# A change to a kernel

A Trainium2 kernel in raw Bass for eight cores. Each change is traced through the code before it is run; then its result is given, and at the end why.

## The inputs

From the reference program:

~~~python
kernel_name = 'mk_prb_d1_jaxref_1024_67bb10'
def setup_inputs(seed: int = 0):
    np.random.seed(seed)
    _w = jnp.asarray
    def _L0_attn_setup():
        import jax, jax.numpy as jnp
        import numpy as np
        DIM = 1024
        HEADS = 16
        HEAD_DIM = 64
        WINDOW = 64
        key = jax.random.key(seed)
        ks = jax.random.split(key, 9)
        s = lambda fan_in: 1.0 / np.sqrt(fan_in)
        x = jax.random.normal(ks[0], (2, 2048, DIM), dtype=jnp.float32)
        W1 = jax.random.uniform(ks[1], (DIM, DIM), jnp.float32, -s(DIM), s(DIM))
        b1 = jax.random.uniform(ks[2], (DIM,), jnp.float32, -s(DIM), s(DIM))
        W2 = jax.random.uniform(ks[3], (DIM, DIM), jnp.float32, -s(DIM), s(DIM))
        b2 = jax.random.uniform(ks[4], (DIM,), jnp.float32, -s(DIM), s(DIM))
        Wg = jax.random.uniform(ks[5], (3 * HEADS * HEAD_DIM, DIM), jnp.float32, -s(DIM), s(DIM))
        bg = jax.random.uniform(ks[6], (3 * HEADS * HEAD_DIM,), jnp.float32, -s(DIM), s(DIM))
        Wo = jax.random.uniform(ks[7], (DIM, HEADS * HEAD_DIM), jnp.float32, -s(HEADS * HEAD_DIM), s(HEADS * HEAD_DIM))
        bo = jax.random.uniform(ks[8], (DIM,), jnp.float32, -s(HEADS * HEAD_DIM), s(HEADS * HEAD_DIM))
        return {'x': x, 'W1': W1, 'b1': b1, 'W2': W2, 'b2': b2, 'Wg': Wg, 'bg': bg, 'Wo': Wo, 'bo': bo}
    _L0_attn_in = _L0_attn_setup()
    def _L0_ffn_setup():
        import jax, jax.numpy as jnp
        import numpy as np
        B, S, D, E, H, K = (4, 2048, 1024, 8, 4096, 2)
        EPS = 1e-06
        def _ln(x, scale, bias):
            m = jnp.mean(x, axis=-1, keepdims=True)
            v = jnp.mean(jnp.square(x - m), axis=-1, keepdims=True)
            return (x - m) * jax.lax.rsqrt(v + EPS) * scale + bias
        key = jax.random.key(seed)
        ks = jax.random.split(key, 4)
        s1 = 1.0 / np.sqrt(D)
        s2 = 1.0 / np.sqrt(H)
        return {'x': jax.random.normal(ks[0], (B, S, D), jnp.float32), 'router_ln_scale': jnp.ones((D,), jnp.float32), 'router_ln_bias': jnp.zeros((D,), jnp.float32), 'router_w': jax.random.normal(ks[1], (E, D), jnp.float32) * s1, 'router_b': jnp.zeros((E,), jnp.float32), 'expert_ln_scale': jnp.ones((E, D), jnp.float32), 'expert_ln_bias': jnp.zeros((E, D), jnp.float32), 'w1': jax.random.normal(ks[2], (E, H, D), jnp.float32) * s1, 'b1': jnp.zeros((E, H), jnp.float32), 'w2': jax.random.normal(ks[3], (E, D, H), jnp.float32) * s2, 'b2': jnp.zeros((E, D), jnp.float32)}
    _L0_ffn_in = _L0_ffn_setup()
    _d = {
        "L0_attn_x": _L0_attn_in["x"],
        "L0_attn_W1": _L0_attn_in["W1"],
        "L0_attn_b1": _L0_attn_in["b1"],
        "L0_attn_W2": _L0_attn_in["W2"],
        "L0_attn_b2": _L0_attn_in["b2"],
        "L0_attn_Wg": _L0_attn_in["Wg"],
        "L0_attn_bg": _L0_attn_in["bg"],
        "L0_attn_Wo": _L0_attn_in["Wo"],
        "L0_attn_bo": _L0_attn_in["bo"],
        "L0_ffn_router_ln_scale": _L0_ffn_in["router_ln_scale"],
        "L0_ffn_router_ln_bias": _L0_ffn_in["router_ln_bias"],
        "L0_ffn_router_w": _L0_ffn_in["router_w"],
        "L0_ffn_router_b": _L0_ffn_in["router_b"],
        "L0_ffn_expert_ln_scale": _L0_ffn_in["expert_ln_scale"],
        "L0_ffn_expert_ln_bias": _L0_ffn_in["expert_ln_bias"],
        "L0_ffn_w1": _L0_ffn_in["w1"],
        "L0_ffn_b1": _L0_ffn_in["b1"],
        "L0_ffn_w2": _L0_ffn_in["w2"],
        "L0_ffn_b2": _L0_ffn_in["b2"],
    }
    _x0 = _d["L0_attn_x"]
    _d["L0_attn_x"] = jax.random.normal(jax.random.fold_in(jax.random.key(seed), 1), (8, 4096, 1024), dtype=_x0.dtype)
    del _x0
    return _d
~~~

## The kernel

This version passes the check below. Parts that the changes do not touch are left out, as marked.

~~~python
import itertools
import numpy as np
import ml_dtypes
import concourse.bass as bass
import concourse.mybir as mybir
from concourse.bass_utils import run_bass_kernel_spmd
F32 = mybir.dt.float32
BF16 = mybir.dt.bfloat16
I32 = mybir.dt.int32
AF = mybir.ActivationFunctionType
ALU = mybir.AluOpType
AX = mybir.AxisListType
D = 1024
T = 4096
NE = 8
HID = 4096
DC = D // 128
TT = T // 128
NPAIR = 8
IB = T // 512
NBB = T // 512
BLK = 256
NPAIRB, NSING = 32, 7
NUNIT = 2 * NPAIRB + NSING
NSLOT = NUNIT * 128
SEQ = [u for j in range(NPAIRB) for u in [(2 * j, 2 * j + 1)] + ([(2 * NPAIRB + j // 4,)] if j % 4 == 3 and j // 4 < NSING else [])]
NBLK = len(SEQ)
UPTO = [0] + list(itertools.accumulate(len(u) for u in SEQ))
PARITY = [sum(len(SEQ[a]) for a in range(b % 2, b + 1, 2)) for b in range(NBLK)]
NCNT = T // 128
FAR = 16384
SKIP = 1 << 20
CROWS = 8
NCONV = 8
CASTS = NE * 512 // CROWS
def steps_of(ib):
    d = 4 * ib
    side = [(d + 1, 0, 64, 448, (0, 128))]
    if d + 4 < TT:
        side.append((d + 4, 448, 448, 64, (0, 64)))
    diagonal = [[(d, 0, 0, 512, (64, 64))], side, [(d + 2, 0, 192, 320, (0, 128)), (d + 3, 320, 320, 192, (0, 128))]]
    out = [[(J, 0, 0, 512, None)] for J in range(d)]
    for place, step in zip((2, 4, 6) if ib == 1 else (2, 5, 8), diagonal):
        out.insert(place, step)
    return out
LEN = [len(steps_of(ib)) for ib in range(IB)]
PER = sum(LEN)
NSTEP = NPAIR * PER
LAG = 3
RING = 4
EVAC = 2
NGRP = 24
def all_steps():
    out = []
    for pr in range(NPAIR):
        for ib in range(IB):
            for i, pieces in enumerate(steps_of(ib)):
                out.append((pr, ib, i, i == LEN[ib] - 1, pieces))
    return out
NS_QK, NS_V, NS_EDGE = 216, 66, 1300
WO_FROM = 24
def filler():
# ... lines 63 to 65 left out
    for pr in range(NPAIR):
        last = pr == NPAIR - 1
        if last:
            cost, ends = [NS_QK] * (16 + 9 * 2 * (TT - 4)), [8, 16] + [16 + 9 * (i + 1) for i in range(2 * (TT - 4))]
        edges = [sum(LEN[:ib]) + LAG for ib in range(IB)]
        first, until = (WO_FROM, PER + LAG) if last else (LAG, PER - 4)
        edge = 0 if last else NS_EDGE
        rate = (sum(cost) - edge * len(edges)) / (until - first)
        budget, used, unit = 0.0, 0.0, 0
        for k in range(PER + (LAG if last else 0)):
            if first <= k < until:
                budget += rate
            if k in edges:
                budget += edge
            if k == until - 1:
                budget = float(sum(cost))
            begun = unit
            while unit < len(cost) and used + cost[unit] <= budget + 1e-6:
                used += cost[unit]
                unit += 1
            plan.append(unit - begun)
            done.append(NGRP * (pr + 1) + sum(e <= unit for e in ends))
        assert unit == len(cost)
    return plan, done
def expert_order():
    n = NBLK * 4
    order = [("first", 0)]
    for k in range(1, n):
        order += [("first", k), ("second", k - 1)]
    return order + [("second", n - 1)]
C_PRI, C_E, C_THR, C_CNT = 0, NE, 2 * NE, 3 * NE
C_BLK = C_CNT + NCNT
C_P = C_BLK + NBLK * NE
C_TOK = C_P + 1
C_Q = C_TOK + TT
C_END = C_Q + 4
def _const_f32():
    c = np.zeros((128, C_END), np.float32)
    p = np.arange(128)
    c[:, C_PRI:C_PRI + NE] = NE - np.arange(NE)
    c[:, C_E:C_E + NE] = np.arange(NE)
    c[:, C_THR:C_THR + 8] = [256 * NPAIRB + 128 * o for o in range(NSING)] + [FAR]
    c[:, C_CNT:C_CNT + NCNT] = 128 * np.arange(NCNT)
    c[:, C_BLK:C_BLK + NBLK * NE] = np.repeat([u[0] // 2 if len(u) == 2 else 4 * (u[0] - 2 * NPAIRB + 1) for u in SEQ], NE)
    c[:, C_P] = p
    c[:, C_TOK:C_TOK + TT] = np.arange(TT) * 128 + p[:, None]
    c[:, C_Q:C_Q + 4] = np.arange(4) * 128 + p[:, None]
    return c
def _const_bf16():
    k = np.arange(128)
    return np.concatenate([np.eye(128), (k[:, None] < k[None, :]), np.ones((128, 128))], 1).astype(ml_dtypes.bfloat16)
def build_nc():
    nc = bass.Bass("TRN2", target_bir_lowering=False)
    def dram(name, shape, dtype, kind):
        return nc.dram_tensor(name, shape, dtype, kind=kind).ap()
    x_h = dram("x", [T, D], F32, "ExternalInput")
    w1ta_h = dram("w1t_a", [D, D], F32, "ExternalInput")
    w2ta_h = dram("w2t_a", [D, D], F32, "ExternalInput")
    wgt_h = dram("wgt", [D, 3 * D], F32, "ExternalInput")
    wot_h = dram("wot", [D, D], F32, "ExternalInput")
# ... lines 126 to 133 left out
    nrm_h = dram("nrm_hbm", [T, D], BF16, "Internal")
    wbf_h = dram("wbf_hbm", [NE * 4 * 128, 16384], BF16, "Internal")
    slot_h = dram("slot_hbm", [NSLOT, 2], F32, "Internal")
    cbf_h = nc.inline_tensor(_const_bf16(), "const_bf16").ap()
    cf_h = nc.inline_tensor(_const_f32(), "const_f32").ap()
    sem = nc.alloc_semaphore
    s_cbf, s_cf, s_pp, s_rb, s_bgr = sem("s_cbf"), sem("s_cf"), sem("s_pp"), sem("s_rb"), sem("s_bgr")
# ... lines 141 to 146 left out
    s_yst = [sem("s_yst0"), sem("s_yst1")]
    s_conv = [sem(f"s_conv{i}") for i in range(NCONV)]
    s_dve, s_act, s_pool = sem("s_dve"), sem("s_act"), sem("s_pool")
    s_const, s_stat, s_rstd, s_xn, s_nrm = sem("s_const"), sem("s_stat"), sem("s_rstd"), sem("s_xn"), sem("s_nrm")
    s_tr, s_xev, s_rmm = sem("s_tr"), sem("s_xev"), sem("s_rmm")
    s_rws, s_brw, s_cb, s_cbs = sem("s_rws"), sem("s_brw"), sem("s_cb"), sem("s_cbs")
    s_mm1, s_a1, s_mm2, s_a2 = sem("s_mm1"), sem("s_a1"), sem("s_mm2"), sem("s_a2")
    s_lgt, s_hot, s_pfx, s_gap, s_gexp, s_pay, s_widx = (
        sem("s_lgt"), sem("s_hot"), sem("s_pfx"), sem("s_gap"), sem("s_gexp"), sem("s_pay"), sem("s_widx"))
    s_fill, s_fillst, s_scat, s_lists = sem("s_fill"), sem("s_fillst"), sem("s_scat"), sem("s_lists")
    s_onesv, s_grp, s_gev = sem("s_onesv"), sem("s_grp"), sem("s_gev")
    s_S, s_ex, s_mk, s_av = sem("s_S"), sem("s_ex"), sem("s_mk"), sem("s_av")
    s_U, s_un = sem("s_U"), sem("s_un")
    s_w = [sem(f"s_w{q}") for q in range(4)]
    s_xg = [sem("s_xg0"), sem("s_xg1")]
    s_ep = [sem(f"s_ep{i}") for i in range(4)]
    s_b2 = [sem("s_b20"), sem("s_b21")]
    s_yg, s_ysc = [sem("s_yg0"), sem("s_yg1")], [sem("s_ysc0"), sem("s_ysc1")]
    s_xtr, s_xe, s_m1, s_h, s_m2 = sem("s_xtr"), sem("s_xe"), sem("s_m1"), sem("s_h"), sem("s_m2")
    s_accb, s_acc = sem("s_accb"), sem("s_acc")
    top = [16512]
    def sb(name, shape, dtype):
        n = int(np.prod(shape[1:])) * (2 if dtype == BF16 else 4)
        t = nc.alloc_sbuf_tensor_at(name, shape, dtype, offset=top[0])
        top[0] += (n + 31) // 32 * 32
        return t
    cbf = sb("cbf", [128, 384], BF16)
    ident, upper, ones = cbf[:, 0:128], cbf[:, 128:256], cbf[:, 256:384]
    bgr = sb("bgr", [128, 24], F32)
    bgv = sb("bgv", [128, 8], BF16)
    widx = sb("widx", [128, NBLK, 4], I32)
    eidx = sb("eidx", [128, NBLK], I32)
    bidx = sb("bidx", [128, NBLK], I32)
    lists = sb("lists", [128, NUNIT, 2], F32)
    sloti = sb("sloti", [128, 2, TT], I32)
    pay = sb("pay", [128, 2, TT, 2], F32)
    fill = lists
    region0 = top[0]
    a2T = sb("a2T", [128, DC, T], BF16)
    region1 = top[0]
    w1ta = sb("w1ta", [128, DC, D], BF16)
    w2ta = sb("w2ta", [128, DC, D], BF16)
    a1bf = sb("a1bf", [128, DC, 512], BF16)
    xnst = sb("xnst", [128, 2, DC, 512], BF16)
    cf = sb("cf", [128, C_END], F32)
    pp = sb("pp", [128, 96], F32)
    b1a, b2a = pp[:, 0:8], pp[:, 8:16]
    rlns, rlnb, rwt = pp[:, 16:24], pp[:, 24:32], pp[:, 32:96]
    st = sb("st", [128, 4, 2, 6], F32)
    mv = sb("mv", [128, 4, 2], F32)
# ... lines 197 to 225 left out
    qT, kT, vaug = (qT0, qT1), (kT0, kT1), (vaug0, vaug1)
    top[0] = region2
    lg = sb("lg", [128, TT, NE], F32)
    rt = [sb(f"rt{i}", [128, TT, NE], F32) for i in range(4)]
    hot1 = sb("hot1", [128, TT, NE], F32)
    hot2 = sb("hot2", [128, TT, NE], F32)
    hotb = sb("hotb", [128, TT, NE], BF16)
    rm = sb("rm", [128, TT, 8], F32)
    ne = sb("ne", [128, 16, NE], F32)
    sg = sb("sg", [128, 16, 8], F32)
    cmpn = sb("cmpn", [128, NE, NCNT], F32)
    cmpf = sb("cmpf", [128, 8, 8], F32)
    cmps = sb("cmps", [128, 2 * TT, 8], F32)
    dlt = sb("dlt", [128, 9], F32)
    cmpb = sb("cmpb", [128, NBLK, NE], F32)
    eb = sb("eb", [128, NBLK], F32)
    same = sb("same", [128, NBLK], F32)
    widf = sb("widf", [128, NBLK, 4], F32)
    slotf = sb("slotf", [128, 2, TT], F32)
    assert top[0] <= region2 + 16384
    top[0] = region2 + 12288 + 16384
    wot_sb = sb("wot_sb", [128, DC, D], BF16)
    xr = sb("xr", [128, 2, D], F32)
    yt = sb("yt", [128, 2, D], F32)
    cvec2 = sb("cvec2", [1, D], BF16)
    bo_sb = yt[0:1, 0, :]
    assert top[0] <= region3
    top[0] = region0
    wq = [sb(f"wq{q}", [128, 16384], BF16) for q in range(4)]
    xg = sb("xg", [128, 2, 2, D], BF16)
    xeT = sb("xeT", [128, 2, DC, BLK], BF16)
    b2s = sb("b2s", [128, 2, D], F32)
    epar = sb("epar", [128, 4, 48], F32)
    assert top[0] <= region2 + 12288 + 16384
    top[0] = region2 + 12288 + 16384
    acc = sb("acc", [128, 2, 2, D], F32)
    top[0] = region3
    hT = sb("hT", [128, 2, 8, BLK], BF16)
    bank = nc.alloc_psum_tensor("bank", [128, 8, 512], F32)
    def bank_bf(b):
        return bank[:, b, :].bitcast(BF16)
# ... lines 267 to 270 left out
    order = expert_order()
    gate = lists[:, :, 1:2]
    def token(c):
        return bass.IndirectOffsetOnAxis(ap=lists[:, c, 0:1].bitcast(I32), axis=0)
    def sync_program(sy):
        sy.dma_start(pp[:], pp_h[:]).then_inc(s_pp, 16)
        for bb in range(2):
            sy.dma_start(xb[:, bb, :, :], x_h[bb * 512:(bb + 1) * 512, :].rearrange(
                "(t p) d -> p t d", p=128)).then_inc(s_x[bb], 16)
            if bb == 0:
                sy.dma_start(cbf[:], cbf_h[:]).then_inc(s_cbf, 16)
                sy.dma_start(bgr[:], bg_h[:]).then_inc(s_bgr, 16)
                sy.dma_start(cf[:], cf_h[:]).then_inc(s_cf, 16)
                sy.dma_start(rbb[:], rb_h.broadcast_to([128, NE])).then_inc(s_rb, 16)
        for bb in range(NBB):
            par = bb % 2
# ... lines 287 to 295 left out
        sy.wait_ge(s_fill, 1)
        sy.dma_start(slot_h.rearrange("(p c) k -> p c k", p=128), fill[:]).then_inc(s_fillst, 16)
        sy.wait_ge(s_scat, 16 * 2 * TT)
        sy.dma_start(lists[:], slot_h.rearrange("(c p) k -> p c k", p=128)).then_inc(s_lists, 16)
        sy.wait_ge(s_av, PER * (NPAIR - 1))
        sy.wait_ge(s_grp, NGRP * NPAIR)
        for t in range(2):
            sy.dma_start(xr[:, t, :], x_h[t * 128:(t + 1) * 128, :]).then_inc(s_xr[t], 16)
        for t in range(TT):
            par = t % 2
            sy.wait_ge(s_gev, NGRP * NPAIR + 2 + 2 * (t + 1))
            if t >= 2:
                sy.wait_ge(s_yst[par], 16 * (t // 2))
            sy.dma_start(y_h[t * 128:(t + 1) * 128, :], yt[:, par, :]).then_inc(s_yst[par], 16)
            if t + 2 < TT:
                sy.wait_ge(s_xr[par], 16 * (t // 2 + 1))
                sy.dma_start(xr[:, par, :], x_h[(t + 2) * 128:(t + 3) * 128, :]).then_inc(s_xr[par], 16)
        sy.wait_ge(s_yst[0], 16 * TT // 2)
        sy.wait_ge(s_yst[1], 16 * TT // 2)
    def gpsimd_program(g):
        n_pool = 0
        last_token, last_row = g.to_reg(T - 1), g.to_reg(NE * 512 - 1)
        def step(ins):
            nonlocal n_pool
            n_pool += 1
            ins.then_inc(s_pool, 1)
            g.wait_ge(s_pool, n_pool)
        def convert(i):
            if i >= NCONV:
                g.wait_ge(s_conv[i % NCONV], 16 * (i // NCONV))
            rows = slice(i * CROWS, (i + 1) * CROWS)
            g.dma_start(wbf_h[rows, :].rearrange("r (k n) -> (r k) n", n=1024),
                        wexp_h[rows, :].rearrange("r (k n) -> (r k) n", n=1024)).then_inc(s_conv[i % NCONV], 16)
        for half in range(2):
            cols = slice(half * 512, (half + 1) * 512)
            g.dma_start(w1ta[:, :, cols], w1ta_h[:, cols].rearrange("(c p) j -> p c j", p=128)).then_inc(s_mlpw1[half], 16)
        def projection_weights(pr, si):
            if pr:
                g.wait_ge(s_wg[si], 16 * pr)
            col = si * D + pr * 128
            g.dma_start(wgs[:, si, :, :], wgt_h[:, col:col + 128].rearrange(
                "(c p) n -> p c n", p=128)).then_inc(s_wg[si], 16)
        step(g.memset(mhalf[:], -0.5))
        n_conv = 0
        for bb in range(NBB):
            par = bb % 2
# ... lines 342 to 345 left out
            if bb >= 2:
                g.wait_ge(s_nrm, bb - 1)
            step(g.tensor_scalar(a, var, 1e-5, None, ALU.add))
            step(g.tensor_tensor(rs1, a, half, ALU.pow))
            step(g.tensor_tensor(a, var, rs1, ALU.mult))
            step(g.tensor_tensor(a, a, rs1, ALU.mult))
            step(g.tensor_scalar(a, a, 1e-6, None, ALU.add))
            step(g.tensor_tensor(rs2, a, half, ALU.pow))
            g.tensor_tensor(rr, rs1, rs2, ALU.mult).then_inc(s_rstd, 1)
            if bb == 0:
                g.dma_start(w2ta[:], w2ta_h.rearrange("(c p) j -> p c j", p=128)).then_inc(s_mlpw2, 16)
            if bb == 2:
                for si in range(3):
                    projection_weights(0, si)
            if bb >= 4:
                for _ in range(64 // CROWS):
                    convert(n_conv)
                    n_conv += 1
        n_scat = 0
        for pr in range(1, NPAIR):
            for si in range(3):
                g.wait_ge(s_grp, NGRP * (pr - 1) + 8 * (si + 1))
                projection_weights(pr, si)
                for i in range((3 if si or pr % 2 else 2) * 64 // CROWS):
                    convert(n_conv)
                    n_conv += 1
                    if i % (64 // CROWS) == 64 // CROWS - 1 and pr == 2 and n_scat < 2 * TT:
                        if n_scat == 0:
                            g.wait_ge(s_fillst, 16)
                            g.wait_ge(s_pay, 1)
                        for _ in range(8):
                            j, t = divmod(n_scat, TT)
                            n_scat += 1
                            g.indirect_dma_start(
                                out=slot_h[:],
                                out_offset=bass.IndirectOffsetOnAxis(ap=sloti[:, j, t:t + 1], axis=0),
                                in_=pay[:, j, t, :], in_offset=None).then_inc(s_scat, 16)
        g.wait_ge(s_S, PER * (NPAIR - 1))
        g.dma_start(wot_sb[:], wot_h.rearrange("(c p) d -> p c d", p=128)).then_inc(s_wot, 16)
        g.wait_ge(s_av, PER * (NPAIR - 1))
        g.dma_start(bo_sb, bo_h[:]).then_inc(s_bo, 16)
        for i in range(NCONV):
            g.wait_ge(s_conv[i], 16 * len(range(i, CASTS, NCONV)))
        g.wait_ge(s_lists, 16)
        g.wait_ge(s_widx, 1)
        def weights(b, q):
            if b:
                g.wait_ge(s_m2, 4 * (b - 1) + q + 1)
                g.wait_ge(s_w[q], 16 * b)
            g.indirect_dma_start(
                out=wq[q][:], out_offset=None, in_=wexp_h[:],
                in_offset=bass.IndirectOffsetOnAxis(ap=widx[:, b, q:q + 1], axis=0),
                bounds_check=last_row, oob_is_err=False).then_inc(s_w[q], 16)
        def rows_in(b):
            if b >= 2:
                g.wait_ge(s_xtr, 2 * (b - 1))
                g.wait_ge(s_xg[b % 2], 16 * PARITY[b - 2])
            for ts, unit in enumerate(SEQ[b]):
                g.indirect_dma_start(
                    out=xg[:, b % 2, ts, :], out_offset=None, in_=nrm_h[:], in_offset=token(unit),
                    bounds_check=last_token, oob_is_err=False).then_inc(s_xg[b % 2], 16)
            if b >= 4:
                g.wait_ge(s_h, 32 * (b - 3))
                g.wait_ge(s_ep[b % 4], 16 * (b // 4))
            g.indirect_dma_start(
                out=epar[:, b % 4, :], out_offset=None, in_=ep_h[:],
                in_offset=bass.IndirectOffsetOnAxis(ap=eidx[:, b:b + 1], axis=0)).then_inc(s_ep[b % 4], 16)
        def bias_in(b):
            if b >= 2:
                g.wait_ge(s_accb, UPTO[b - 1])
                g.wait_ge(s_b2[b % 2], 16 * (b // 2))
            g.indirect_dma_start(
                out=b2s[:, b % 2, :], out_offset=None, in_=b2f_h[:],
                in_offset=bass.IndirectOffsetOnAxis(ap=bidx[:, b:b + 1], axis=0)).then_inc(s_b2[b % 2], 16)
        def sums_in(b):
            for ts, unit in enumerate(SEQ[b]):
                g.indirect_dma_start(
                    out=acc[:, b % 2, ts, :], out_offset=None, in_=y_h[:], in_offset=token(unit),
                    bounds_check=last_token, oob_is_err=False).then_inc(s_yg[b % 2], 16)
        def sums_out(b):
            g.wait_ge(s_acc, 2 * UPTO[b + 1])
            for ts, unit in enumerate(SEQ[b]):
                g.indirect_dma_start(
                    out=y_h[:], out_offset=token(unit), in_=acc[:, b % 2, ts, :], in_offset=None,
                    bounds_check=last_token, oob_is_err=False).then_inc(s_ysc[b % 2], 16)
            g.wait_ge(s_ysc[b % 2], 16 * PARITY[b])
        g.wait_ge(s_grp, NGRP * NPAIR)
        weights(0, 0)
        weights(0, 1)
        g.wait_ge(s_av, NSTEP)
        rows_in(0)
        rows_in(1)
        bias_in(0)
        g.wait_ge(s_grp, n_groups)
        weights(0, 2)
        weights(0, 3)
        g.wait_ge(s_yst[0], 16 * TT // 2)
        g.wait_ge(s_yst[1], 16 * TT // 2)
        sums_in(0)
        for b in range(NBLK):
            if b + 1 < NBLK:
                bias_in(b + 1)
                for q in range(4):
                    weights(b + 1, q)
                    if q == 1 and b + 2 < NBLK:
                        rows_in(b + 2)
            sums_out(b)
            if b + 1 < NBLK:
                sums_in(b + 1)
    def tensor_program(t):
        t.wait_ge(s_brw, 1)
        t.matmul(bank[:, 7, 256:264], ones_f[:], brs[:], start=True, stop=True).then_inc(s_cb, 1)
        t.wait_ge(s_cbf, 16)
        def turn(bb):
            for i in range(4):
                tt = bb * 4 + i
                t.wait_ge(s_xn, tt + 1)
                if tt >= 2:
                    t.wait_ge(s_xev, tt - 1)
                for c in range(DC):
                    ins = t.transpose(bank_bf(tt % 2)[:, c * 128:(c + 1) * 128],
                                      xnbf[:, i, c * 128:(c + 1) * 128], ident)
                ins.then_inc(s_tr, 1)
# ... lines 469 to 479 left out
        for bb in range(NBB):
            for jc in range(DC):
                if bb == 0 and jc % 4 == 0:
                    t.wait_ge(s_mlpw1[jc // 4], 16)
                if bb == NBB - 1 and jc == 2:
                    t.wait_ge(s_xev, TT)
                    t.wait_ge(s_hot, 1)
# ... lines 487 to 510 left out
        def projection(pr):
            for i in range(NGRP):
                n = NGRP * pr + i
                si, g = divmod(i, 8)
                b = 6 + n % 2
                if g == 0:
                    t.wait_ge(s_wg[si], 16 * (pr + 1))
                if n >= 2:
                    t.wait_ge(s_gev, n - 1)
# ... lines 520 to 535 left out
        def output_projection():
# ... lines 537 to 546 left out
            for tt in range(TT):
                for dch in range(2):
# ... lines 549 to 556 left out
                    t.matmul(bank[:, b, :], ones[0:1, :], cvec2[0:1, dch * 512:(dch + 1) * 512],
                             start=False, stop=True).then_inc(s_grp, 1)
                    yield
        def scores(k):
            pr, ib, i, _, pieces = steps[k]
            if i == 0 and ib == 0:
                t.wait_ge(s_gev, NGRP * pr + 16)
            if k >= 2:
# ... lines 565 to 572 left out
        def values(k):
# ... lines 574 to 584 left out
            for h in range(2):
                for j, (J, c0, q0, n, _) in enumerate(pieces):
                    ins = t.matmul(bank[:, 4 + h, q0:q0 + n], vaug[pr % 2][:, J, h * 64:h * 64 + 128],
                                   pbuf[:, k % RING, h, c0:c0 + n], start=(i == 0),
                                   stop=(last and j == len(pieces) - 1))
            ins.then_inc(s_av, 1)
        t.wait_ge(s_hot, 1)
        for _ in projection(0):
            pass
        t.wait_ge(s_widx, 1)
        for k in range(NSTEP + LAG):
            if k < NSTEP:
                if k % PER == 0:
                    pr = k // PER
                    between = projection(pr + 1) if pr + 1 < NPAIR else output_projection()
                scores(k)
            for _ in range(plan[k]):
# ... lines 602 to 605 left out
        def turn_tokens(b, half):
            if b or half:
                t.wait_ge(s_xe, 2 * b + half)
            t.wait_ge(s_xg[b % 2], 16 * PARITY[b])
            for c in range(4):
                for ts in range(len(SEQ[b])):
                    kc = 4 * half + c
                    ins = t.transpose(bank_bf(3)[:, c * 256 + ts * 128:c * 256 + ts * 128 + 128],
                                      xg[:, b % 2, ts, kc * 128:(kc + 1) * 128], ident)
            ins.then_inc(s_xtr, 1)
        for _ in range(9 * 2 * 2):
            next(between)
        turn_tokens(0, 0)
        for _ in range(9 * 2):
            next(between)
        turn_tokens(0, 1)
        for _ in between:
            pass
        t.wait_ge(s_U, NPAIR * IB)
        t.wait_ge(s_gev, n_groups)
        for which, k in order:
            b, q = divmod(k, 4)
            nu = len(SEQ[b])
            if which == "first":
                t.wait_ge(s_w[q], 16 * (b + 1))
                if q == 0:
                    t.wait_ge(s_xe, 2 * (b + 1))
                for js in range(8):
                    m = (k * 8 + js) // 2
                    if js % 2 == 0 and m >= 3:
                        t.wait_ge(s_h, 2 * m - 4)
                    for kc in range(DC):
                        ins = t.matmul(bank[:, m % 3, (js % 2) * BLK:(js % 2) * BLK + 128 * nu],
                                       wq[q][:, kc * 1024 + js * 128:kc * 1024 + js * 128 + 128],
                                       xeT[:, b % 2, kc, 0:128 * nu], start=(kc == 0), stop=(kc == DC - 1))
                    ins.then_inc(s_m1, 1)
                if q in (1, 2) and b + 1 < NBLK:
                    turn_tokens(b + 1, q - 1)
            else:
                t.wait_ge(s_h, 8 * (k + 1))
                for ts in range(nu):
                    if q == 0 and b:
                        t.wait_ge(s_acc, 2 * UPTO[b - 1] + 2 * min(ts + 1, len(SEQ[b - 1])))
                    for js in range(8):
                        for dch in range(2):
                            ins = t.matmul(bank[:, 4 + 2 * ts + dch, :], hT[:, k % 2, js, ts * 128:(ts + 1) * 128],
                                           wq[q][:, 8192 + js * 1024 + dch * 512:8192 + js * 1024 + (dch + 1) * 512],
                                           start=(q == 0 and js == 0), stop=(q == 3 and js == 7))
                ins.then_inc(s_m2, 1)
    def scalar_program(sc):
        for bb in range(NBB):
            for jc in range(DC):
                if bb == 0 and jc == 0:
                    sc.wait_ge(s_pp, 16)
                sc.wait_ge(s_mm1, bb * DC + jc + 1)
                if jc == 0 and bb:
                    sc.wait_ge(s_mm2, DC * bb)
                sc.activation(a1bf[:, jc, :], bank[:, 2 + jc % 2, :], AF.Silu, bias=b1a[:, jc:jc + 1]).then_inc(s_a1, 1)
# ... lines 664 to 670 left out
        for k in range(NSTEP):
            n = sum(p[3] for p in steps[k][4])
            sc.wait_ge(s_S, k + 1)
            if k >= RING:
# ... lines 675 to 678 left out
        sc.wait_ge(s_un, NPAIR * IB)
        for k in range(4 * NBLK):
            b, q = divmod(k, 4)
            n_tok = 128 * len(SEQ[b])
            if q == 0:
                sc.wait_ge(s_ep[b % 4], 16 * (b // 4 + 1))
            for js in range(8):
                n = k * 8 + js
                if js % 2 == 0:
                    sc.wait_ge(s_m1, n + 2)
                if js == 0 and k >= 2:
                    sc.wait_ge(s_m2, k - 1)
                sc.activation(hT[:, k % 2, js, 0:n_tok], bank[:, (n // 2) % 3, (js % 2) * BLK:(js % 2) * BLK + n_tok],
                              AF.Gelu, bias=epar[:, b % 4, q * 8 + js:q * 8 + js + 1]).then_inc(s_h, 1)
    def vector_program(v):
        done = 0
        def step(ins):
            nonlocal done
            done += 1
            ins.then_inc(s_dve, 1)
            v.wait_ge(s_dve, done)
        v.memset(ones_f[:], 1.0)
        v.wait_ge(s_pp, 16)
        rw = rwt.rearrange("p (c e) -> p c e", e=NE)
        v.tensor_tensor(rws[:], rw, rlns.unsqueeze(2).broadcast_to([128, DC, NE]), ALU.mult).then_inc(s_rws, 1)
        step(v.tensor_tensor(brw[:], rw, rlnb.unsqueeze(2).broadcast_to([128, DC, NE]), ALU.mult))
        v.reduce_sum(brs[:].unsqueeze(2), brw[:].rearrange("p c e -> p e c"), axis=AX.X).then_inc(s_brw, 1)
        def statistics(bb):
            v.wait_ge(s_x[bb % 2], 16 * (bb // 2 + 1))
            for i in range(4):
                for h in range(2):
                    ins = v.bn_stats(st[:, i, h, :], xb[:, bb % 2, i, h * 512:(h + 1) * 512])
            step(ins)
            for i in range(4):
                ins = v.bn_aggr(mv[:, i, :], st[:, i, :, :].rearrange("p h s -> p (h s)"))
            ins.then_inc(s_stat, 1)
# ... lines 715 to 729 left out
        def columns(bb):
            for i in range(4):
                tt = bb * 4 + i
                v.wait_ge(s_tr, tt + 1)
                if i == 0 and bb >= 2:
                    v.wait_ge(s_mm1, DC * (bb - 1))
                    v.wait_ge(s_rmm, 4 * (bb - 1))
                v.tensor_copy(xnst[:, bb % 2, :, i * 128:(i + 1) * 128],
                              bank_bf(tt % 2).rearrange("p (c t) -> p c t", c=DC)).then_inc(s_xev, 1)
# ... lines 739 to 757 left out
        def first_of_the_largest(src, hot, col):
            step(v.reduce_max(rm[:, :, col:col + 1], src[:], axis=AX.X))
            step(v.tensor_tensor(rt[0][:], src[:], rm[:, :, col:col + 1].broadcast_to(all3), ALU.is_equal))
            step(v.tensor_tensor(rt[0][:], rt[0][:], pri, ALU.mult))
            step(v.reduce_max(rm[:, :, 2:3], rt[0][:], axis=AX.X))
            step(v.tensor_tensor(hot[:], rt[0][:], rm[:, :, 2:3].broadcast_to(all3), ALU.is_equal))
# ... lines 764 to 772 left out
        whole = bank[:, 0, 256:512].rearrange("p (t e) -> p t e", e=NE)
# ... lines 774 to 783 left out
        def running(dst, op, a, b):
            w = dst.shape[-1]
            chain = (dst, a, b, dst)
            for i, d in enumerate((1, 2, 4)):
                v.tensor_copy(chain[i + 1][:, 0:d], chain[i][:, 0:d])
                step(v.tensor_tensor(chain[i + 1][:, d:w], chain[i][:, d:w], chain[i][:, 0:w - d], op))
# ... lines 790 to 802 left out
        step(v.tensor_tensor(first_p, upto, prs, ALU.subtract))
        v.tensor_scalar(near, first_p, 256.0, None, ALU.mult)
        v.tensor_scalar(limit, prs, 256.0, None, ALU.mult)
        step(v.tensor_scalar(far, place, 128.0, float(FAR), ALU.mult, ALU.add))
        step(v.scalar_tensor_tensor(far, upto, -256.0, far, ALU.mult, ALU.add))
        n7 = NSING
# ... lines 809 to 815 left out
        step(v.tensor_tensor(rank, rank, free, ALU.subtract))
        step(v.tensor_tensor(cmpf[:, 0:n7, 0:n7], rank.unsqueeze(1).broadcast_to([128, n7, n7]),
                             iota[:, 0:n7].unsqueeze(2).broadcast_to([128, n7, n7]), ALU.is_equal))
        step(v.tensor_tensor(cmpf[:, 0:n7, 0:n7], cmpf[:, 0:n7, 0:n7],
                             where.unsqueeze(1).broadcast_to([128, n7, n7]), ALU.mult))
        v.memset(dlt[:, 0:1], 0.0)
        v.memset(dlt[:, 8:9], float((256 * NPAIRB - FAR) // 128))
        step(v.reduce_sum(moved.unsqueeze(2), cmpf[:, 0:n7, 0:n7], axis=AX.X))
        step(v.tensor_tensor(dlt[:, 1:8], moved, iota[:, 0:n7], ALU.subtract))
        step(v.tensor_tensor(sg[:, 10, :], dlt[:, 1:9], dlt[:, 0:8], ALU.subtract))
        step(v.tensor_scalar(sg[:, 11, :], sg[:, 10, :], 128.0, None, ALU.mult))
        step(v.tensor_tensor(rt[2][:], total[:], inside, ALU.add))
        step(v.tensor_tensor(rt[2][:], rt[2][:], whole, ALU.subtract))
        step(v.tensor_tensor(rt[3][:], rt[2][:], limit.unsqueeze(1).broadcast_to(all3), ALU.is_ge))
        step(v.tensor_tensor(rt[3][:], rt[3][:], far.unsqueeze(1).broadcast_to(all3), ALU.mult))
        step(v.tensor_tensor(rt[2][:], rt[2][:], near.unsqueeze(1).broadcast_to(all3), ALU.add))
        step(v.tensor_tensor(rt[2][:], rt[2][:], rt[3][:], ALU.add))
        for j, hot in enumerate((hot1, hot2)):
            step(v.tensor_tensor(rt[3][:], rt[2][:], hot[:], ALU.mult))
            step(v.reduce_sum(slotf[:, j, :].unsqueeze(2), rt[3][:], axis=AX.X))
        every = [128, 2 * TT, 8]
        slots = slotf[:].rearrange("p j t -> p (j t)")
        step(v.tensor_tensor(cmps[:], slots.unsqueeze(2).broadcast_to(every),
                             cf[:, C_THR:C_THR + 8].unsqueeze(1).broadcast_to(every), ALU.is_ge))
        step(v.tensor_tensor(cmps[:], cmps[:], sg[:, 11, :].unsqueeze(1).broadcast_to(every), ALU.mult))
        step(v.reduce_sum(lg[:, 0:8, :].rearrange("p t e -> p (t e)").unsqueeze(2), cmps[:], axis=AX.X))
        step(v.tensor_tensor(slots, slots, lg[:, 0:8, :].rearrange("p t e -> p (t e)"), ALU.add))
        step(v.tensor_copy(sloti[:], slotf[:]))
        step(v.tensor_tensor(cmpb[:], cf[:, C_BLK:C_BLK + NBLK * NE].rearrange("p (b e) -> p b e", e=NE),
                             upto.unsqueeze(1).broadcast_to([128, NBLK, NE]), ALU.is_ge))
        step(v.reduce_sum(eb[:].unsqueeze(2), cmpb[:], axis=AX.X))
        step(v.tensor_scalar(eb[:], eb[:], float(NE - 1), None, ALU.min))
        v.tensor_scalar(tmp, upto, 2.0, None, ALU.mult)
        step(v.tensor_scalar(gone, rank, float(2 * NPAIRB), None, ALU.add))
        step(v.tensor_tensor(cmpf[:, 0:n7, :], gone.unsqueeze(2).broadcast_to([128, n7, NE]),
                             tmp.unsqueeze(1).broadcast_to([128, n7, NE]), ALU.is_ge))
        step(v.reduce_sum(who.unsqueeze(2), cmpf[:, 0:n7, :], axis=AX.X))
        step(v.scalar_tensor_tensor(gone, who, float(NE) - 0.5, free, ALU.is_lt, ALU.mult))
        v.tensor_tensor(who, who, gone, ALU.mult)
        v.tensor_tensor(taken, taken, iota[:, 0:n7], ALU.mult)
        step(v.tensor_tensor(free, free, gone, ALU.subtract))
        step(v.tensor_tensor(who, who, later, ALU.add))
        step(v.tensor_tensor(who, who, taken, ALU.add))
        single = eb[:, 0:5 * n7].rearrange("p (s k) -> p s k", k=5)[:, :, 4]
        step(v.tensor_tensor(single, single, free, ALU.mult))
        step(v.tensor_tensor(single, single, who, ALU.add))
        v.memset(same[:, 0:1], 0.0)
        step(v.tensor_tensor(same[:, 1:NBLK], eb[:, 1:NBLK], eb[:, 0:NBLK - 1], ALU.is_equal))
        v.tensor_copy(bidx[:], eb[:])
        v.tensor_scalar(eidx[:], eb[:], 128.0, cf[:, C_P:C_P + 1], ALU.mult, ALU.add)
        step(v.scalar_tensor_tensor(widf[:], eb[:].unsqueeze(2).broadcast_to([128, NBLK, 4]), 512.0,
                                    cf[:, C_Q:C_Q + 4].unsqueeze(1).broadcast_to([128, NBLK, 4]), ALU.mult, ALU.add))
        step(v.scalar_tensor_tensor(widf[:], same[:].unsqueeze(2).broadcast_to([128, NBLK, 4]), float(SKIP),
                                    widf[:], ALU.mult, ALU.add))
        v.tensor_copy(widx[:], widf[:]).then_inc(s_widx, 1)
        v.wait_ge(s_nst[0], 16 * NBB // 2)
        v.wait_ge(s_nst[1], 16 * NBB // 2)
        v.wait_ge(s_tr, TT)
        v.memset(vaug0[:, :, 64:128], 1.0).then_inc(s_onesv, 1)
        def projected(n):
            pr, i = divmod(n, NGRP)
            b = 6 + n % 2
            v.wait_ge(s_grp, n + 1)
            if pr < NPAIR:
                si, g = divmod(i, 8)
                if pr >= 2 and g == 0:
                    v.wait_ge(s_S, PER * (pr - 1))
                    v.wait_ge(s_av, PER * (pr - 1))
                if si < 2:
                    dst = (qT, kT)[si][pr % 2]
                    v.tensor_scalar(dst[:, g * 512:(g + 1) * 512], bank[:, b, :], bgr[:, si * 8 + pr:si * 8 + pr + 1],
                                    None, ALU.add).then_inc(s_gev, 1)
                else:
                    v.tensor_copy(
                        vaug[pr % 2][:, 4 * g:4 * g + 4, :].rearrange("p t (a d) -> p t a d", d=64)[:, :, 0:3:2, :],
# ... lines 891 to 893 left out
            if i < 2:
# ... lines 895 to 897 left out
                return
            tt, dch = divmod(i - 2, 2)
            par = tt % 2
            if dch == 0:
# ... lines 902 to 910 left out
        v.wait_ge(s_gexp, 1)
        step(v.tensor_scalar(rm[:, :, 5:6], rm[:, :, 4:5], 1.0, None, ALU.add))
        step(v.reciprocal(rm[:, :, 6:7], rm[:, :, 5:6]))
        for j in range(2):
            v.tensor_copy(pay[:, j, :, 0:1].bitcast(I32), cf[:, C_TOK:C_TOK + TT].unsqueeze(2))
        v.tensor_copy(pay[:, 0, :, 1:2], rm[:, :, 6:7])
        v.tensor_tensor(pay[:, 1, :, 1:2], rm[:, :, 6:7], rm[:, :, 4:5], ALU.mult).then_inc(s_pay, 1)
        v.wait_ge(s_pay, 1)
        v.memset(vaug1[:, :, 64:128], 1.0).then_inc(s_onesv, 1)
        def normalize_sums(pr, ib):
# ... lines 921 to 924 left out
            step(v.reciprocal(rden[:], den[:].rearrange("p (b j) -> p b j", j=32)[:, :, 0]))
            step(v.transpose(den[:].rearrange("p (b j) -> p b j", j=32), rden[:].unsqueeze(2).broadcast_to([128, 16, 32])))
            yield
            for h in range(2):
# ... lines 929 to 934 left out
        for k in range(NSTEP + EVAC):
            if k < NSTEP and any(p[4] for p in steps[k][4]):
                v.wait_ge(s_ex, k + 1)
                for _, c0, _, _, (m0, w) in steps[k][4]:
# ... lines 939 to 957 left out
        for _ in sums:
# ... lines 959 to 962 left out
        def tokens_half(b, half):
            v.wait_ge(s_ep[b % 4], 16 * (b // 4 + 1))
            v.wait_ge(s_xtr, 2 * b + half + 1)
            if b >= 2:
                v.wait_ge(s_m1, 32 * (b - 1))
            for c in range(4):
                kc = 4 * half + c
                n_tok = 128 * len(SEQ[b])
                ins = v.tensor_scalar(xeT[:, b % 2, kc, 0:n_tok], bank_bf(3)[:, c * 256:c * 256 + n_tok],
                                      epar[:, b % 4, 32 + kc:33 + kc], epar[:, b % 4, 40 + kc:41 + kc],
                                      ALU.mult, ALU.add)
            ins.then_inc(s_xe, 1)
# ... lines 975 to 1007 left out
def _chunks(a):
    return np.reshape(a, (DC, 128)).T
def _prep_host(inputs):
    A = np.ascontiguousarray
# ... lines 1012 to 1036 left out
def kernel(**inputs):
    in_maps = _prep_host({k: np.asarray(v) for k, v in inputs.items()})
    nc = build_nc()
    res = run_bass_kernel_spmd(nc, in_maps, core_ids=list(range(8)))
    out = np.stack([np.asarray(r["y"]) for r in res.results], axis=0)
    return out.astype(np.float32)
~~~

## The check

Each version is built for the chip and then run in the instruction-level simulator with its race detector on. The run must end, and the outputs must be finite and agree with the reference within bounds. A version can fail by a data race, a semaphore race, a deadlock, NaN or inf, wrong values, a read of memory that it has not written, or a refusal by the build. The simulator fills memory that was never written with NaN and refuses most reads of bytes that still belong to an earlier tile. The race detector takes semaphore waits and drains, with what follows from them, as order. Queue order serves between TensorE's matmuls and transposes, except in the row-tile case below; on another engine it does not order a compute instruction's write after an earlier compute instruction's read, whatever the distance. It also counts as data races, when nothing orders them, two engines on one PSUM bank and 32-partition quadrant, reads included; two matmuls from different row tiles of one tiling mode into one bank and quadrant; and two Pool instructions in which different Q7 cores both read or both write the same 16 partitions, the cores being counted from each operand's start partition. A wait on an engine's compute instruction covers its earlier compute instructions. Most reads of SBUF or PSUM bytes last written under another tensor's name are refused, padding included.

## Change 1, to the kernel above

~~~diff
--- before.py
+++ after.py
@@ -32,7 +32,12 @@
 SKIP = 1 << 20
 CROWS = 8
 NCONV = 8
-CASTS = NE * 512 // CROWS
+PER_EXPERT = 512 // CROWS
+CASTS = NE * PER_EXPERT
+EARLY, LATE = 3, 16
+BESIDE = [b for b in range(NBLK) if b % 5 < 3][:(NE - EARLY) * PER_EXPERT // LATE]
+CAST_UPTO = [EARLY * PER_EXPERT + LATE * sum(a <= b for a in BESIDE) for b in range(NBLK)]
+READY = [(EARLY * PER_EXPERT if b < 3 else CAST_UPTO[b - 3]) // PER_EXPERT - 1 for b in range(NBLK)]
 def steps_of(ib):
     d = 4 * ib
     side = [(d + 1, 0, 64, 448, (0, 128))]
@@ -98,12 +103,14 @@
 C_P = C_BLK + NBLK * NE
 C_TOK = C_P + 1
 C_Q = C_TOK + TT
-C_END = C_Q + 4
+C_READY = C_Q + 4
+C_END = C_READY + NBLK
 def _const_f32():
     c = np.zeros((128, C_END), np.float32)
     p = np.arange(128)
     c[:, C_PRI:C_PRI + NE] = NE - np.arange(NE)
     c[:, C_E:C_E + NE] = np.arange(NE)
+    c[:, C_READY:C_READY + NBLK] = READY
     c[:, C_THR:C_THR + 8] = [256 * NPAIRB + 128 * o for o in range(NSING)] + [FAR]
     c[:, C_CNT:C_CNT + NCNT] = 128 * np.arange(NCNT)
     c[:, C_BLK:C_BLK + NBLK * NE] = np.repeat([u[0] // 2 if len(u) == 2 else 4 * (u[0] - 2 * NPAIRB + 1) for u in SEQ], NE)
@@ -175,6 +182,7 @@
     bgr = sb("bgr", [128, 24], F32)
     bgv = sb("bgv", [128, 8], BF16)
     widx = sb("widx", [128, NBLK, 4], I32)
+    lidx = sb("lidx", [128, NBLK, 4], I32)
     eidx = sb("eidx", [128, NBLK], I32)
     bidx = sb("bidx", [128, NBLK], I32)
     lists = sb("lists", [128, NUNIT, 2], F32)
@@ -241,6 +249,8 @@
     eb = sb("eb", [128, NBLK], F32)
     same = sb("same", [128, NBLK], F32)
     widf = sb("widf", [128, NBLK, 4], F32)
+    wlat = sb("wlat", [128, NBLK, 4], F32)
+    late = sb("late", [128, NBLK], F32)
     slotf = sb("slotf", [128, 2, TT], F32)
     assert top[0] <= region2 + 16384
     top[0] = region2 + 12288 + 16384
@@ -315,6 +325,7 @@
     def gpsimd_program(g):
         n_pool = 0
         last_token, last_row = g.to_reg(T - 1), g.to_reg(NE * 512 - 1)
+        last_cast = {e: g.to_reg((e + 1) * 512 - 1) for e in sorted(set(READY))}
         def step(ins):
             nonlocal n_pool
             n_pool += 1
@@ -366,36 +377,42 @@
             for si in range(3):
                 g.wait_ge(s_grp, NGRP * (pr - 1) + 8 * (si + 1))
                 projection_weights(pr, si)
-                for i in range((3 if si or pr % 2 else 2) * 64 // CROWS):
+                for _ in range(min(64 // CROWS, EARLY * PER_EXPERT - n_conv)):
                     convert(n_conv)
                     n_conv += 1
-                    if i % (64 // CROWS) == 64 // CROWS - 1 and pr == 2 and n_scat < 2 * TT:
-                        if n_scat == 0:
-                            g.wait_ge(s_fillst, 16)
-                            g.wait_ge(s_pay, 1)
-                        for _ in range(8):
-                            j, t = divmod(n_scat, TT)
-                            n_scat += 1
-                            g.indirect_dma_start(
-                                out=slot_h[:],
-                                out_offset=bass.IndirectOffsetOnAxis(ap=sloti[:, j, t:t + 1], axis=0),
-                                in_=pay[:, j, t, :], in_offset=None).then_inc(s_scat, 16)
+                if pr >= 2 and n_scat < 2 * TT:
+                    if n_scat == 0:
+                        g.wait_ge(s_fillst, 16)
+                        g.wait_ge(s_pay, 1)
+                    for _ in range(8):
+                        j, t = divmod(n_scat, TT)
+                        n_scat += 1
+                        g.indirect_dma_start(
+                            out=slot_h[:],
+                            out_offset=bass.IndirectOffsetOnAxis(ap=sloti[:, j, t:t + 1], axis=0),
+                            in_=pay[:, j, t, :], in_offset=None).then_inc(s_scat, 16)
         g.wait_ge(s_S, PER * (NPAIR - 1))
         g.dma_start(wot_sb[:], wot_h.rearrange("(c p) d -> p c d", p=128)).then_inc(s_wot, 16)
         g.wait_ge(s_av, PER * (NPAIR - 1))
         g.dma_start(bo_sb, bo_h[:]).then_inc(s_bo, 16)
-        for i in range(NCONV):
-            g.wait_ge(s_conv[i], 16 * len(range(i, CASTS, NCONV)))
         g.wait_ge(s_lists, 16)
         g.wait_ge(s_widx, 1)
         def weights(b, q):
+            if q == 0 and (b == 0 or READY[b] > READY[b - 1]):
+                for i in range(NCONV):
+                    g.wait_ge(s_conv[i], 16 * len(range(i, (READY[b] + 1) * PER_EXPERT, NCONV)))
             if b:
                 g.wait_ge(s_m2, 4 * (b - 1) + q + 1)
-                g.wait_ge(s_w[q], 16 * b)
+                g.wait_ge(s_w[q], 32 * b)
             g.indirect_dma_start(
                 out=wq[q][:], out_offset=None, in_=wexp_h[:],
+                in_offset=bass.IndirectOffsetOnAxis(ap=lidx[:, b, q:q + 1], axis=0),
+                bounds_check=last_row, oob_is_err=False).then_inc(s_w[q], 16)
+            g.wait_ge(s_w[q], 32 * b + 16)
+            g.indirect_dma_start(
+                out=wq[q][:], out_offset=None, in_=wbf_h[0:(READY[b] + 1) * 512, :],
                 in_offset=bass.IndirectOffsetOnAxis(ap=widx[:, b, q:q + 1], axis=0),
-                bounds_check=last_row, oob_is_err=False).then_inc(s_w[q], 16)
+                bounds_check=last_cast[READY[b]], oob_is_err=False).then_inc(s_w[q], 16)
         def rows_in(b):
             if b >= 2:
                 g.wait_ge(s_xtr, 2 * (b - 1))
@@ -447,6 +464,10 @@
                 bias_in(b + 1)
                 for q in range(4):
                     weights(b + 1, q)
+                    if b in BESIDE and q:
+                        for _ in range(LATE // 2 if q == 3 else LATE // 4):
+                            convert(n_conv)
+                            n_conv += 1
                     if q == 1 and b + 2 < NBLK:
                         rows_in(b + 2)
             sums_out(b)
@@ -627,7 +648,7 @@
             b, q = divmod(k, 4)
             nu = len(SEQ[b])
             if which == "first":
-                t.wait_ge(s_w[q], 16 * (b + 1))
+                t.wait_ge(s_w[q], 32 * (b + 1))
                 if q == 0:
                     t.wait_ge(s_xe, 2 * (b + 1))
                 for js in range(8):
@@ -867,7 +888,14 @@
                                     cf[:, C_Q:C_Q + 4].unsqueeze(1).broadcast_to([128, NBLK, 4]), ALU.mult, ALU.add))
         step(v.scalar_tensor_tensor(widf[:], same[:].unsqueeze(2).broadcast_to([128, NBLK, 4]), float(SKIP),
                                     widf[:], ALU.mult, ALU.add))
-        v.tensor_copy(widx[:], widf[:]).then_inc(s_widx, 1)
+        step(v.tensor_tensor(late[:], eb[:], cf[:, C_READY:C_READY + NBLK], ALU.is_gt))
+        step(v.scalar_tensor_tensor(wlat[:], late[:].unsqueeze(2).broadcast_to([128, NBLK, 4]), float(SKIP),
+                                    widf[:], ALU.mult, ALU.add))
+        step(v.tensor_copy(widx[:], wlat[:]))
+        step(v.tensor_scalar(late[:], late[:], -1.0, 1.0, ALU.mult, ALU.add))
+        step(v.scalar_tensor_tensor(wlat[:], late[:].unsqueeze(2).broadcast_to([128, NBLK, 4]), float(SKIP),
+                                    widf[:], ALU.mult, ALU.add))
+        v.tensor_copy(lidx[:], wlat[:]).then_inc(s_widx, 1)
         v.wait_ge(s_nst[0], 16 * NBB // 2)
         v.wait_ge(s_nst[1], 16 * NBB // 2)
         v.wait_ge(s_tr, TT)
~~~

### Trace

1. Hunks in order.
   - Constants: `PER_EXPERT`, `BESIDE`, `CAST_UPTO` and `READY` are added.
   - `cf` gains `NBLK` columns at `C_READY`.
   - `lidx` is allocated before `region0`; `wlat` and `late` go into the routing scratch.
   - Pool gets the `last_cast` registers.
   - The early cast loop is capped, and the scatters move out of it into `pr >= 2`.
   - The full `s_conv` wait goes. `weights` gets a partial wait and two gathers per `s_w[q]` (32 per block).
   - Casts are issued inside the expert loop.
   - TensorE waits `32 * (b + 1)`.
   - VectorE builds `widx` and `lidx` through `late`.

2. Cast counts. `CASTS` is 512 and `PER_EXPERT` is 64. `bb` 4 to 7 issues 4 x 8 = 32. The 21 (`pr`, `si`) visits issue `min(8, 192 - n_conv)`: twenty give 160, so 192, and the last gives 0. `BESIDE` wants 5*64//16 = 20 blocks: 0,1,2,5,6,7,10,11,12,15,16,17,20,21,22,25,26,27,30,31. Each gives 4+4+8 = 16 at q = 1,2,3, so 320 and 512 in all. Block 31 lies inside `b + 1 < NBLK` (39 blocks), so no cast is lost.

3. Is `READY` ever ahead of the issued casts? `CAST_UPTO[5]` is 256, so `READY[8]` = 3. `weights(8, 0)` is called in iteration 7, after iterations 5 and 6, with 272 issued; its wait needs 256. Likewise `CAST_UPTO[11]` = 320 gives `READY[14]` = 4, `[17]` = 384 gives `READY[20]` = 5, `[25]` = 448 gives `READY[28]` = 6, and `[31]` = 512 gives `READY[34]` = 7. `weights(34, 0)` runs in iteration 33, two after the last cast. Block 0 needs 192, all issued before it. No wait is for an unissued cast.

4. Do the waits on `s_conv` name the right increments? For `READY` = 3 each of eight semaphores must reach 16*32. Cast 256 on `s_conv[0]` itself first waits `16 * 32`, so at most one cast per semaphore is in flight. The Trainium skill's DMA page warns against two in-flight DMAs on one semaphore; here the wait in `convert` excludes that. The wait means casts 0 to 255 have landed.

5. Can a gather race with a cast into `wbf_h`? For blocks 1 to 7 the source is `wbf_h[0:1536, :]`, while in-flight casts are number 192 and up, rows 1536 and up. At block 8 the slice grows to 2048 after casts up to 255 are awaited; later ones start at row 2048. At block 34 the slice is the whole tensor and all 512 are awaited. Every growth of `READY` has its wait at q = 0, before any gather of that block. Disjoint, even if the whole slice counts as read, and every row in it has been written.

6. Two gathers into `wq[q]`. The first waits `s_m2 >= 4*(b-1)+q+1` and `s_w[q] >= 32*b`; then `g.wait_ge(s_w[q], 32 * b + 16)` precedes the second. The writes are ordered by completion. TensorE waits `32 * (b + 1)`, which needs both. For b = 0: 16, then 32, and TensorE waits 32. For b = 38: 1232, 1248, and TensorE waits 1248. No other increment can meet a wait, since the next gather needs TensorE's `s_m2`.

7. Does exactly one gather supply the rows? `late` is `eb > READY`. Not late: `widx` = `widf`, at most READY*512+511, equal to `last_cast`, and `lidx` has `SKIP` added, beyond `last_row` 4095. Late: the opposite. With `same` set, `widf` already has 2^20; adding another gives about 2^21, exact in FP32 and out of range in both, so the old weights stay. For b = 0, `same` is 0, so every partition of `wq` is written by one of the two. The row layout matches: `convert` keeps r and k, n order on both sides. Rounding from F32 to BF16 happens once on either path. Casting gathers from `wexp_h` are issued from Pool, where the skill's DMA page puts casts.

8. VectorE chain. `late` is written under `step`, `wlat` under `step`, the `widx` copy under `step`, then `late` and `wlat` are rewritten and copied to `lidx`, which carries `s_widx`. Each read follows a wait on its writer, and the rewrite of `wlat` follows the completed `widx` copy. `eidx` and `bidx` copies are covered by later `step` waits. Pool waits `s_widx` before any gather. `late` shapes [128, 39] match the `C_READY` slice; the broadcasts to [128, 39, 4] have the form already used for `same`.

9. Does later reuse of the scratch race with the last read of `wlat`? The `lidx` copy is not a `step`, but `step(v.tensor_scalar(rm[:, :, 5:6], ...))` follows on VectorE and its wait covers earlier instructions, before the `vaug1` memset. The exact tenants after that are partly left out.

10. Space in the scratch, against `region2 + 16384`, in bytes. `lg` 1024, `rt` 4096, `hot1` and `hot2` 2048, `hotb` 512, `rm` 1024: 8704. `ne` 512, `sg` 512, `cmpn` 1024, `cmpf` 256, `cmps` 2048: 13056. `dlt` 64, `cmpb` 1248, `eb` 160, `same` 160, `widf` 640: 15328. `slotf` 256: 15584. New `wlat` is 624 rounded to 640 and `late` 156 rounded to 160: 16384. The assert is `<=`, so it holds with zero to spare.

11. Other space. `lidx` adds 640 before `region0`; `cf` goes from 405 to 444 columns, 1632 to 1792 bytes. `region0` is 20352. The expert layout needs 131072+8192+8192+8192+768 = 156416 from `region0`, up to `region2 + 28672`; `region0` and the regions behind it shift together. The lines placing `region2` and `region3` are left out, so the total cannot be formed; growth is at most 800 bytes.

12. Scatters. 64 are issued 8 per visit: `pr` 2 and 3 give 48, `pr` 4 gives 16. Sync's `s_scat` wait of 1024 is met by `pr` 4; `lists` follows, and Sync's next wait is for the end of pair 6. The waits on `s_fillst` and `s_pay` travelled with the block. `pay` and `sloti` lie below `region0`, so they stay live.

13. Can the new inline waits deadlock Pool? `weights(b+1, q)` waits `s_m2 >= 4b+q+1`. For q = 3 that is "second" 4b+3, which TensorE runs after "first" 4b+4, needing `s_w[0]` of block b+1, issued earlier, and `xeT` of b+1, whose rows came in an earlier iteration. `convert` and the mid wait on `s_w` depend only on DMAs. No cycle. The removed full `s_conv` wait is replaced at block 0 and completed at block 34.

14. Forecast. No fault was found. The riskiest new access is the gather from `wbf_h[0:(READY[b] + 1) * 512, :]` beside running casts; the `s_conv` wait at q = 0 with that slice closes it. What remains uncertain is the unseen placement behind a growth of at most 800 bytes, and six more Pool registers, on whose limit the Trainium skill does not say. The version is expected to pass.

Verdict before the run: it passes the check (chance of passing: 83 in 100).

### Result

The version passed the check. It also gave the right result on a Trainium2 chip.

## Why change 1 passed

A near version failed with a data race:

~~~text
RaceCondition: Single-core race (core 0)
WRITE(wq0_112) without proper synchronization with prior op WRITE(wq0_112) that updates s_w0 to 16, but this WRITE only waited on s_w0 >= 0. Both are SDMA packets (numbered per (queue, engine) ring, over the whole run, in the order their producers registered them): prior is packets on SWDGE queue 0 (qPoolDynamic) engines 0,1,2,3,4,5,6,7,8,9,10,11,12,13,14,15 (#285 on engine 0); current is packets on SWDGE queue 0 (qPoolDynamic) engines 0,1,2,3,4,5,6,7,8,9,10,11,12,13,14,15 (#286 on engine 0): same ring (engine 0), but no packet from #285 up to (not including) #286 carries DMB or WB, and a bit  [cut]
[cut]
~~~

From that version to this one:

~~~diff
--- before.py
+++ after.py
@@ -326,4 +326,5 @@
         n_pool = 0
         last_token, last_row = g.to_reg(T - 1), g.to_reg(NE * 512 - 1)
+        last_cast = {e: g.to_reg((e + 1) * 512 - 1) for e in sorted(set(READY))}
         def step(ins):
             nonlocal n_pool
@@ -405,11 +406,12 @@
                 g.wait_ge(s_w[q], 32 * b)
             g.indirect_dma_start(
-                out=wq[q][:], out_offset=None, in_=wbf_h[:],
-                in_offset=bass.IndirectOffsetOnAxis(ap=widx[:, b, q:q + 1], axis=0),
-                bounds_check=last_row, oob_is_err=False).then_inc(s_w[q], 16)
-            g.indirect_dma_start(
                 out=wq[q][:], out_offset=None, in_=wexp_h[:],
                 in_offset=bass.IndirectOffsetOnAxis(ap=lidx[:, b, q:q + 1], axis=0),
                 bounds_check=last_row, oob_is_err=False).then_inc(s_w[q], 16)
+            g.wait_ge(s_w[q], 32 * b + 16)
+            g.indirect_dma_start(
+                out=wq[q][:], out_offset=None, in_=wbf_h[0:(READY[b] + 1) * 512, :],
+                in_offset=bass.IndirectOffsetOnAxis(ap=widx[:, b, q:q + 1], axis=0),
+                bounds_check=last_cast[READY[b]], oob_is_err=False).then_inc(s_w[q], 16)
         def rows_in(b):
             if b >= 2:
~~~

The place where it could most easily have broken is `wq[q]`, which each block now fills by two gathers, both incrementing `s_w[q]`. The rule comes from the message and from the Trainium skill's DMA page: two DMAs on the same ring that write the same bytes are not ordered by issue, and the full completion count shows that the first has landed.

The line that keeps it right is `g.wait_ge(s_w[q], 32 * b + 16)`. It stands between the gather from `wexp_h` and the gather from `wbf_h`.

In the near version the two gathers were issued back to back, in the other order. Its message names two writes of `wq0` on the same Pool ring. The earlier brings `s_w0` to 16, while the later "only waited on s_w0 >= 0", which at `b` = 0 means no wait at all, since the wait for `32 * b` stands under `if b:`. The added wait supplies that 16. `SKIP` leaves at most one gather with rows in bounds, yet the detector still reported the pair.

The same hunk narrows the source to `wbf_h[0:(READY[b] + 1) * 512, :]`. That keeps it off rows still being cast, since `READY` grows only with the `s_conv` wait at `q == 0`. The printed part of the near message does not speak of that pair. No run of the wait without the narrowing is shown.

The trace in hindsight. Step 6 decided the case: the wait for 16 (1232 at `b` = 38) orders the second write, and 32 (1248) releases TensorE. Step 14 ranked the `wbf_h` source above `wq[q]`, where the near version's reported race lay, but both were closed by printed lines.

Recounts agree: 32 + 160 + 320 = 512 casts; `READY` grows at blocks 8, 14, 20, 28 and 34; the scratch is exactly 16384 bytes.

Step 9 rests on left-out buffer placement, and step 7's single rounding on the left-out declaration of `wexp_h`. The result settles step 11's placement and step 14's doubt about six Pool registers for this build, and the chip run gave right values.

To carry over. Where a change fills the same bytes of one buffer by two gathers from the same queue, check for a wait on the first one's full completion count before the second is issued, even if bounds checks are meant to let only one of them write.
